# Transformer block: causal attention, shared feed-forward and top-two mixture of experts

A Trainium2 kernel in raw Bass, and a series of changes to it. Each change is traced through the code, then its result is given.

The kernel walks the 4096 tokens in 16 pairs of 128-row tiles; each slot runs attention for one pair, routing and the shared feed-forward units for the pair before it, and the down projection for the pair before that. Normalised rows are scattered by expert into `row_tab`, and padding rows with ids of their own fill the gaps. A second phase takes 72 blocks of 128 rows through a ring of `RING` slots: SP loads `rows`, PE, ACT and DVE compute the expert, and Pool scatters `eo` into `exp_tab` by the ids in the rows. A last loop on SP and DVE adds the two weighted expert outputs of each token to its row loaded from `xs_tab` and stores `out`. Most fp32 matmuls are three products of high and low parts, and all order between engines comes from named counting semaphores.

## The inputs

The reference program's inputs, by name, type and shape:

~~~text
L0_attn_x: float32 [4, 1024, 256]
L0_attn_qkv: float32 [256, 768]
L0_attn_o_proj: float32 [256, 256]
L0_attn_gamma: float32 [256]
L0_attn_beta: float32 [256]
L0_ffn_gate_w: float32 [8, 256]
L0_ffn_shared_gate_w: float32 [1, 256]
L0_ffn_shared_gate_up_w: float32 [1408, 256]
L0_ffn_shared_down_w: float32 [256, 704]
L0_ffn_w13: float32 [8, 352, 256]
L0_ffn_w2: float32 [8, 256, 176]
~~~

## The kernel

This version passes the check below. Parts that the changes do not touch are left out, as marked.

~~~python
import math
import concourse.bass as bass
from concourse import mybir
B, S, D = 4, 1024, 256
T = B * S
P = 128
NP = T // (2 * P)
SLOTS = S // (2 * P)
KD = D // P
F = 704
UNITS = 6
NE = 8
FE = 176
FH = FE // 2
ROWS = T + P
RW = 2 * D + 2
SPARE = 2 * NE
NBLK = (2 * T + NE * (P - 1)) // P + 1
RING = 4
EPS = 1e-5
SCALE = 1.0 / math.sqrt(D)
UP = 1024.0
MASKED = -1e30
def program(nc, x, wqT, wkT, wvT, wo, gamma_beta, router, wgu, wsd, w13, w2, out):
    dt = mybir.dt
    f32, f32r, f16, bf16, i32 = dt.float32, dt.float32r, dt.float16, dt.bfloat16, dt.int32
    ALU, ACT, AX = mybir.AluOpType, mybir.ActivationFunctionType, mybir.AxisListType
    ds = bass.ds
    row_tab = nc.dram_tensor("row_tab", ((NE * ROWS + (SPARE - NE) * P), RW), f16, kind="Internal").ap()
    exp_tab = nc.dram_tensor("exp_tab", (2 * T + SPARE * P, D), f32, kind="Internal").ap()
    xs_tab = nc.dram_tensor("xs_tab", (T, D), f32, kind="Internal").ap()
    top = [-(-nc.sbuf_base // 64) * 64]
    size = {f32: 4, f32r: 4, f16: 2, bf16: 2, i32: 4}
    def place(name, shape, dtype, at=None):
        n = size[dtype]
        for d in shape[1:]:
            n *= d
        where = top[0] if at is None else at
        if at is None:
            top[0] += -(-n // 32) * 32
        return nc.alloc_sbuf_tensor_at(name, shape, dtype, offset=where)
# ... lines 42 to 46 left out
    p32 = place("p32", [P, S], f32)
    p16 = place("p16", [P, 2, S], f16)
    pT = place("pT", [P, 2, 2 * SLOTS, P], f32r)
    base_ffn = top[0]
    yT = place("yT", [P, 2, KD, 2 * P], f32r)
    hT = place("hT", [P, 2, UNITS, 2 * P], f32r)
    x_in = place("x_in", [P, 2, 2, D], f32)
    xz = place("xz", [P, 2, 2, D], f32)
    x1 = place("x1", [P, 4, 2, D], f32)
    n32 = place("n32", [P, 2, D], f32)
    n16 = place("n16", [P, 2, 2, D], f16)
    y16 = place("y16", [P, 2, 2, 2, RW], f16)
    xg = place("xg", [P, KD, 2 * P], f32)
    th = place("th", [P, 2, 2 * P], f32)
    h32 = place("h32", [P, 2, 2 * P], f32)
    stage = place("stage", [P, 3, F], f32)
    wA = place("wA", [P, 2, KD, D], f32r)
# ... lines 64 to 123 left out
    at = [base_att]
    def later(name, shape, dtype, room):
        n = size[dtype]
        for d in shape[1:]:
            n *= d
        t = place(name, shape, dtype, at=at[0])
        at[0] += -(-n // 32) * 32
        assert at[0] <= room
        return t
    rows = later("rows", [P, RING, RW], f16, base_ffn)
    rT = later("rT", [P, 2, 2, KD, P], f32r, base_ffn)
    eth = later("eth", [P, 2, FE], f32, base_ffn)
    eh = later("eh", [P, 2, FE], f32, base_ffn)
    ehT = later("ehT", [P, 2, 2, 2, P], f32r, base_ffn)
    eo = later("eo", [P, RING, D], f32, base_ffn)
    pad_rows = later("pad_rows", [P, 2 * D], f16, base_ffn)
    pad_ids = later("pad_ids", [P, SPARE], i32, base_ffn)
    at = [base_ffn + 16384]
    tb = later("tb", [1, NBLK, NE], f32, base_ffn + 24576)
    tbb = later("tbb", [1, NBLK, NE], f32, base_ffn + 24576)
    tw = later("tw", [1, 4, NBLK], f32, base_ffn + 24576)
    at = [base_ffn]
    cx = later("cx", [P, RING, 3, 2, D], f32, base_ffn + 24576)
    scores = nc.alloc_psum_tensor("scores", [P, 2 * 512], f32)
    banks = [scores[:, 0:512], scores[:, 512:1024]]
    banks += [nc.alloc_psum_tensor(f"bank{i}", [P, 512], f32)[:, :] for i in range(2, 8)]
    s_banks = banks[0:2]
    t_banks = banks[2:4]
    o_bank, x_bank = banks[4], banks[7]
    g_banks = banks[5:7]
    sems = {}
    def sem(name):
        if name not in sems:
            sems[name] = nc.alloc_semaphore(name)
        return sems[name]
    def wait(e, name, n):
        if isinstance(n, int) and n <= 0:
            return
        e.wait_ge(sem(name), n)
    def chained(e, name, per, n):
        count = [0]
        def link(ins):
            count[0] += 1
            ins.then_inc(sem(name), 1)
            wait(e, name, n * per + count[0])
        return link, count
    def bc(ap, n):
        return ap.rearrange("p (a o) -> p a o", o=1).to_broadcast([P, ap.shape[1], n])
    def products(pe, dst, lhs, rhs, first=True, last=True):
        for n, (a, b) in enumerate(((0, 0), (0, 1), (1, 0))):
            ins = pe.matmul(dst, lhs(a), rhs(b), start=first and n == 0, stop=last and n == 2)
        return ins
    def slots(e, slot):
        for j in range(SLOTS):
            slot(0, j)
        with e.Fori(1, B) as b:
            for j in range(SLOTS):
                slot(b, j)
# ... lines 182 to 188 left out
    N_FFN = len(chunks)
# ... lines 190 to 194 left out
    NW = len(chunks)
# ... lines 196 to 199 left out
    def halves(n, hl):
        dst = chunks[n][1](hl)
        return dst.rearrange("p (k n) -> p k n", k=1) if len(dst.shape) == 2 else dst
    turns = {0: range(0, N_FFN), 1: range(N_FFN, N_FFN + 3), 2: range(N_FFN + 3, N_FFN + 6),
             3: range(N_FFN + 6, N_W13)}
    with nc.Block() as block:
        @block.sync
        def _(sp):
            def first_row(pair):
                return pair * 2 * P if isinstance(pair, int) else sp.snap(pair * 2 * P)
# ... lines 210 to 224 left out
            def load_chunk(n):
                wait(sp, "w_split", n - 2)
                rows_ = staged(n).shape[0]
                sp.dma_start(staged(n), chunks[n][0].rearrange("(k p) n -> p k n", p=rows_)
                             ).then_inc(sem(f"w_loaded{n % 3}"), 16)
# ... lines 230 to 232 left out
            def slot(b, j):
                s = b * SLOTS + j
                load_x((s + 2) % NP, j % 2, ("xz_done", s + 1))
                if not isinstance(s, int) or s >= 2:
                    store_xs(b, j)
                if s in turns if isinstance(s, int) else False:
                    while chunk[0] < min(turns[s].stop + 3, N_W13):
                        load_chunk(chunk[0])
                        chunk[0] += 1
            def store_xs(b, j):
                p2 = b * SLOTS + j - 2
                row = first_row(p2)
                wait(sp, "xs_done", 2 * p2 + 2)
                sp.dma_start(xs_tab[ds(row, 2 * P), :].rearrange("(t p) d -> p t d", p=P),
                             x1[:, (j + 2) % 4, :, :]).then_inc(sem(f"xs_stored{j % 2}"), 16)
            slots(sp, slot)
            for j in (0, 1):
                store_xs(B, j)
            for n in range(N_W13, NW):
                load_chunk(n)
            def store_pads(n, row):
                sp.dma_start(row_tab[ds(row, P), 0:2 * D], pad_rows[:, :]).then_inc(sem("pads_stored"), 16)
                sp.dma_start(row_tab[ds(row, P), 2 * D:RW], pad_ids[:, n:n + 1].bitcast(f16)
                             ).then_inc(sem("pads_stored"), 16)
            sp.wait_ge(sem("pad_rows_built"), 1)
            for n in range(NE, SPARE):
                store_pads(n, NE * ROWS + (n - NE) * P)
            sp.wait_ge(sem("pad_ready"), 1)
            for n in range(NE):
                store_pads(n, sp.value_load(pad_i[0:1, n:n + 1], min_val=0, max_val=NE * ROWS - P))
            sp.wait_ge(sem("pads_stored"), 32 * SPARE)
            sp.wait_ge(sem("table_done"), 1)
            for par in (0, 1):
                sp.wait_ge(sem(f"rows_stored{par}"), 64 * (NP // 2))
            def load_rows(n, u):
                r = sp.value_load(tab_r[0:1, ds(n, 1)], min_val=0, max_val=NE * ROWS + (SPARE - NE - 1) * P)
                wait(sp, f"scattered{u}", n * 4 - 4 * u)
                sp.dma_start(rows[:, u, :], row_tab[ds(r, P), :]).then_inc(sem(f"rows_loaded{u}"), 16)
            sp.wait_ge(sem("vlo_done"), NP + 1)
            for u in range(RING):
                load_rows(u, u)
            with sp.Fori(1, NBLK // RING) as i:
                for u in range(RING):
                    load_rows(i * RING + u, u)
            sp.wait_ge(sem("xs_done"), 2 * NP)
            for par in (0, 1):
                sp.wait_ge(sem(f"xs_stored{par}"), 16 * (NP // 2))
            for u in range(RING):
                sp.wait_ge(sem(f"scattered{u}"), 16 * (NBLK // RING))
            def load_parts(pair, u, *waits):
                own = [first_row(pair), first_row(pair), first_row(pair + T // (2 * P))]
                for w in waits:
                    wait(sp, *w)
                for k, src in enumerate((xs_tab, exp_tab, exp_tab)):
                    sp.dma_start(cx[:, u, k, :, :],
                                 src[ds(own[k], 2 * P), :].rearrange("(t p) d -> p t d", p=P)
                                 ).then_inc(sem(f"parts_loaded{u}"), 16)
            def store_out(pair, u):
                row = first_row(pair)
                sp.wait_ge(sem("combined"), pair + 1)
                sp.dma_start(out[ds(row, 2 * P), :].rearrange("(t p) d -> p t d", p=P),
                             cx[:, u, 0, :, :]).then_inc(sem(f"out_stored{u}"), 16)
            for u in range(RING):
                load_parts(u, u)
            with sp.Fori(0, NP // RING - 1) as i:
                for u in range(RING):
                    store_out(i * RING + u, u)
                for u in range(RING):
                    load_parts(i * RING + RING + u, u, (f"out_stored{u}", i * 16 + 16))
            for u in range(RING):
                store_out(NP - RING + u, u)
            for u in range(RING):
                sp.wait_ge(sem(f"out_stored{u}"), 16 * (NP // RING))
        @block.tensor
        def _(pe):
            X16 = x_bank.bitcast(f16)
            def qk(b, j, a):
                s = b * SLOTS + j
                wait(pe, "qlo_done", s + 1)
# ... lines 312 to 326 left out
                    if c + w == n:
                        ins = pe.matmul(s_banks[c // 512][:, w - 2 * P:w], identr[:, :], mask[:, a, :],
                                        start=False, stop=True)
                ins.then_inc(sem("qk_done"), 1)
            def down(b, j, t):
                p = b * SLOTS + j - 2
                wait(pe, "hlo_done", (UNITS - 1) * (p + 1))
                wait(pe, "hlast_done", p + 1)
                wait(pe, "hhi_done", UNITS * p + UNITS)
                wait(pe, "pThi_done" if t == 0 else "pTlo_done", min(2 * (p + 2), 2 * NP) if isinstance(p, int) else 2 * (p + 2))
                if p == NP - 1 if isinstance(p, int) else False:
                    pe.wait_ge(sem("xs_done"), 2 * NP - 2)
                for k in range(UNITS):
                    q0 = 64 if k == UNITS - 1 else 0
                    ins = products(pe, t_banks[t][:, 0:D],
                                   lambda hl: hT[q0:P, hl, k, t * P:(t + 1) * P],
                                   lambda hl: wS[q0:P, hl, k, :],
                                   first=k == 0, last=k == UNITS - 1)
                ins.then_inc(sem("down_done"), 1)
# ... lines 346 to 409 left out
            def unit(b, j, u):
                p = b * SLOTS + j - 1
                wait(pe, "yT_done", p + 1)
                wait(pe, "h_done", UNITS * p + u - 1)
                g = g_banks[u % 2]
                for i in range(1 if u == UNITS - 1 else 2):
# ... lines 416 to 453 left out
            def slot(b, j, last=False):
                s = b * SLOTS + j
                known = isinstance(s, int)
                if not last:
                    qk(b, j, 0)
                if not known or s >= 2:
                    down(b, j, 0)
                    down(b, j, 1)
                if not known or s >= 1:
                    transpose_y(b, j)
                if not last:
                    transpose_p(b, j, 0)
                if not known or s >= 1:
                    logits(b, j)
                if not last:
                    pv(b, j, 0)
                    qk(b, j, 1)
                    transpose_x(b, j)
                if not known or s >= 1:
                    if known and s == 1:
                        pe.wait_ge(sem("w_split"), N_FFN)
                    unit(b, j, 0)
                    unit(b, j, 1)
                if not last:
                    transpose_p(b, j, 1)
                if not known or s >= 1:
                    prefix(b, j)
                    unit(b, j, 2)
                    unit(b, j, 3)
                if not last:
                    q_proj(b, j)
                    pv(b, j, 1)
                    v_proj(b, j)
                if not known or s >= 1:
                    unit(b, j, 4)
                    unit(b, j, 5)
            slots(pe, slot)
            slot(B, 0, last=True)
            pe.wait_ge(sem("prefix_read"), NP)
            pe.matmul(s_banks[0][:, 0:NE], ones[:, :], cum[:, (NP - 1) % 2, 2, :], start=True, stop=True
                      ).then_inc(sem("count_done"), 1)
            down(B, 1, 0)
            down(B, 1, 1)
            def rows_T(n, u, m):
                wait(pe, f"rows_loaded{u}", (m + 1) * 16)
                wait(pe, "rT_done", n - 1)
                for hl in range(2):
                    for k in range(KD):
                        o = hl * 256 + k * P
                        ins = pe.transpose(banks[u % 2].bitcast(f16)[:, o:o + P],
                                           rows[:, u, hl * D + k * P:hl * D + (k + 1) * P], ident16[:, :])
                ins.then_inc(sem("rT_tp"), 1)
            def expert_gu(n, u):
                e_ = pe.value_load(tab_e[0:1, ds(n, 1)], min_val=0, max_val=NE - 1)
                wait(pe, "rT_done", n + 1)
                wait(pe, "eh_done", n - 1)
                for k in range(KD):
                    ins = products(pe, banks[2 + u % 2][:, 0:2 * FE], lambda hl: rT[:, u % 2, hl, k, :],
                                   lambda hl: wE[:, hl, ds(e_, 1), k, :].rearrange("p a n -> p (a n)"),
                                   first=k == 0, last=k == KD - 1)
                ins.then_inc(sem("egu_done"), 1)
            def inner_T(n, u):
                wait(pe, "eh_done", n + 1)
                wait(pe, "ehT_done", n - 1)
                for c in range(2):
                    ins = pe.transpose(banks[4 + u % 2][0:FH, c * P:(c + 1) * P],
                                       eh[:, u % 2, c * FH:(c + 1) * FH], identf[:, :])
                ins.then_inc(sem("ehT_tp"), 1)
            def expert_down(n, u):
                e_ = pe.value_load(tab_e[0:1, ds(n, 1)], min_val=0, max_val=NE - 1)
                wait(pe, "ehT_done", n + 1)
                wait(pe, "eo_done", n - 1)
                for c in range(2):
                    ins = products(pe, banks[6 + u % 2][:, 0:D], lambda hl: ehT[0:FH, u % 2, hl, c, :],
                                   lambda hl: w2s[0:FH, hl, ds(e_, 1), c, :].rearrange("p a n -> p (a n)"),
                                   first=c == 0, last=c == 1)
                ins.then_inc(sem("edown_done"), 1)
            def step(n, u, m):
                known = isinstance(n, int)
                if not known or n + 1 < NBLK:
                    rows_T(n + 1, (u + 1) % RING, m + (u + 1) // RING)
                if not known or n < NBLK:
                    expert_gu(n, u)
                if not known or 0 <= n - 1 < NBLK:
                    inner_T(n - 1, (u - 1) % RING)
                if not known or 0 <= n - 2 < NBLK:
                    expert_down(n - 2, (u - 2) % RING)
            pe.wait_ge(sem("w_split"), NW)
            pe.wait_ge(sem("xs_done"), 2 * NP)
            rows_T(0, 0, 0)
            for n in range(RING):
# ... lines 545 to 551 left out
        def _(act):
# ... lines 553 to 562 left out
            def y_T(b, j):
                p = b * SLOTS + j - 1
                wait(act, "yT_tp", p + 1)
                wait(act, "gu_done", UNITS * p)
                act.activation(yT[:, :, :, :].rearrange("p h k n -> p (h k n)"), X16[:, :], ACT.Copy,
                               scale=1.0 / UP).then_inc(sem("yT_done"), 1)
            def p_T(b, j, a):
# ... lines 570 to 573 left out
                act.activation(pT[:, 0, 0:n, :].rearrange("p k q -> p (k q)"),
                               t_banks[0].bitcast(f16)[:, 0:n * P], ACT.Copy).then_inc(sem("pThi_done"), 1)
            def route_acts(b, j):
                p = b * SLOTS + j - 1
# ... lines 578 to 604 left out
            def unit_tanh(b, j, u):
                p = b * SLOTS + j - 1
                wait(act, "gu_done", UNITS * p + u + 1)
                wait(act, "h_done", UNITS * p + u - 1)
                m = 64 if u == UNITS - 1 else P
                act.activation(th[0:m, u % 2, :], g_banks[u % 2][0:m, 0:256], ACT.Tanh, scale=0.5
                               ).then_inc(sem("th_done"), 1)
            def h_hi(b, j, u):
                p = b * SLOTS + j - 1
                wait(act, "h_done", UNITS * p + u + 1)
                wait(act, "down_done", 2 * p)
                q0 = 64 if u == UNITS - 1 else 0
                act.activation(hT[q0:P, 0, u, :], h32[q0:P, u % 2, :], ACT.Copy).then_inc(sem("hhi_done"), 1)
            def slot(b, j, last=False):
                s = b * SLOTS + j
                behind = not isinstance(s, int) or s >= 1
                if not last:
                    exps(b, j, 0)
                if behind:
                    y_T(b, j)
                if not last:
                    p_T(b, j, 0)
                if behind:
                    route_acts(b, j)
                if not last:
                    exps(b, j, 1)
                    x_gamma(b, j)
                if behind:
                    unit_tanh(b, j, 0)
                    unit_tanh(b, j, 1)
                    h_hi(b, j, 0)
                if not last:
                    x_hi(b, j)
                    p_T(b, j, 1)
                if behind:
                    h_hi(b, j, 1)
                    unit_tanh(b, j, 2)
                    unit_tanh(b, j, 3)
                    h_hi(b, j, 2)
                    h_hi(b, j, 3)
                if not last:
                    q_hi(b, j)
                    v_hi(b, j)
                if behind:
                    unit_tanh(b, j, 4)
                    unit_tanh(b, j, 5)
                    h_hi(b, j, 4)
                    h_hi(b, j, 5)
                if s in turns if isinstance(s, int) else False:
                    for n in turns[s]:
                        split(n)
            def split(n):
                act.wait_ge(sem(f"w_loaded{n % 3}"), 16 * (n // 3 + 1))
                act.activation(halves(n, 0), staged(n), ACT.Copy).then_inc(sem("w_hi"), 1)
# ... lines 659 to 668 left out
            slot(B, 0, last=True)
            act.wait_ge(sem("vlo_done"), NP + 1)
            for n in range(N_W13, NW):
                split(n)
            def step(n, u):
                known = isinstance(n, int)
                if not known or n + 1 < NBLK:
                    wait(act, "rT_tp", n + 2)
                    wait(act, "egu_done", n)
                    v = (u + 1) % 2
                    act.activation(rT[:, v, :, :, :].rearrange("p h k n -> p (h k n)"),
                                   banks[v].bitcast(f16)[:, 0:512], ACT.Copy, scale=1.0 / UP
                                   ).then_inc(sem("rT_done"), 1)
                if not known or 0 <= n < NBLK:
                    wait(act, "egu_done", n + 1)
                    wait(act, "eh_done", n - 1)
                    act.activation(eth[:, u % 2, :], banks[2 + u % 2][:, 0:FE], ACT.Tanh, scale=0.5
                                   ).then_inc(sem("eth_done"), 1)
                if not known or 0 <= n - 1 < NBLK:
                    v = (u - 1) % 2
                    wait(act, "ehT_tp", n)
                    wait(act, "edown_done", n - 2)
                    act.activation(ehT[0:FH, v, 0, :, :].rearrange("p k n -> p (k n)"), banks[4 + v][0:FH, 0:256],
                                   ACT.Copy).then_inc(sem("ehThi_done"), 1)
# ... lines 693 to 701 left out
        def _(dve):
            X16 = x_bank.bitcast(f16)
            ts, tt, stt = dve.tensor_scalar, dve.tensor_tensor, dve.scalar_tensor_tensor
            def x_stats(b, j, k=2):
                q = b * SLOTS + j + k
                par = (j + k) % 2
                loads = (b * SLOTS + (j + k) - par) * 8 + 16
                wait(dve, f"x_loaded{par}", loads)
                link, n = chained(dve, "xstat_steps", 2, q)
                dve.bn_stats(st[:, 0, :], x_in[:, par, 0, :])
                link(dve.bn_stats(st[:, 1, :], x_in[:, par, 1, :]))
                wait(dve, "xn_done", q - 1)
                dve.memset(idle_dve[:, :], 0.0)
                dve.bn_aggr(mv1[:, par, 0, :], st[:, 0, :])
                link(dve.bn_aggr(mv1[:, par, 1, :], st[:, 1, :]))
                assert n[0] == 2
                wait(dve, "xpow_done", q)
                ts(b1[:, 0, :], mv1[:, par, :, 1], EPS, None, ALU.add)
                ts(b1[:, 1, :], mv1[:, par, :, 1], (1 + EPS) / UP / UP, EPS * EPS / UP / UP, ALU.mult, ALU.add
                   ).then_inc(sem("xbase_done"), 1)
            def x_norm(b, j):
# ... lines 723 to 743 left out
            def q_lo(b, j):
                q = b * SLOTS + j + 1
                wait(dve, "qhi_done", q + 1)
                flat = lambda hl: qT[:, hl, (j + 1) % 2, :, :].rearrange("p k n -> p (k n)")
                tt(flat(1), x_bank[:, :], flat(0).bitcast(f32), ALU.subtract).then_inc(sem("qlo_done"), 1)
            def v_lo(b, j):
                q = b * SLOTS + j + 1
                c = ((j + 1) % SLOTS) * 2
                wait(dve, "vhi_done", q + 1)
                flat = lambda hl: vp[:, hl, c:c + 2, :].rearrange("p k n -> p (k n)")
                tt(flat(1), x_bank[:, :], flat(0).bitcast(f32), ALU.subtract).then_inc(sem("vlo_done"), 1)
            def row_max(b, j, a):
                g = (b * SLOTS + j) * 2 + a
# ... lines 757 to 762 left out
            def p_lo(b, j, a):
                g = (b * SLOTS + j) * 2 + a
                n = (2 * j + a + 1) * P
                wait(dve, "pexp_done", g + 1)
                tt(p16[:, 1, 0:n], p32[:, 0:n], p16[:, 0, 0:n], ALU.subtract).then_inc(sem("plo_done"), 1)
            def pT_lo(b, j, a):
                g = (b * SLOTS + j) * 2 + a
# ... lines 770 to 772 left out
                dve.tensor_copy(pT[:, 1, 0:n, :].rearrange("p k q -> p (k q)"),
                                t_banks[1].bitcast(f16)[:, 0:n * P]).then_inc(sem("pTlo_done"), 1)
            def attended(b, j, a):
                s = b * SLOTS + j
# ... lines 777 to 781 left out
                wait(dve, "xz_done", s + 1)
                if not isinstance(s, int):
                    dve.wait_ge(sem(f"xs_stored{par}"), (s - 4 - par) * 8 + 16)
                elif s >= 4:
                    dve.wait_ge(sem(f"xs_stored{par}"), ((s - 4) // 2 + 1) * 16)
                stt(x1[:, ring, a, :], o_bank[:, a * D:(a + 1) * D], rinv[:, a:a + 1], xz[:, par, a, :],
                    ALU.mult, ALU.add).then_inc(sem("x1_done"), 1)
                wait(dve, "x1_done", g + 1)
                dve.bn_stats(st[:, 2 + a, :], x1[:, ring, a, :]).then_inc(sem("st2_done"), 1)
                wait(dve, "st2_done", g + 1)
                dve.memset(idle_dve[:, :], 0.0)
                dve.bn_aggr(mv2[:, par, a, :], st[:, 2 + a, :]).then_inc(sem("mv2_done"), 1)
                if a == 1:
                    wait(dve, "mv2_done", g + 1)
                    wait(dve, "ypow_done", s)
                    ts(b2[:, :], mv2[:, par, :, 1], EPS, 1.0 / UP / UP, ALU.add, ALU.mult
                       ).then_inc(sem("ybase_done"), 1)
            def y_norm(b, j):
# ... lines 800 to 820 left out
            def shared_sum(b, j, t):
                p = b * SLOTS + j - 2
                wait(dve, "down_done", 2 * p + t + 1)
                row = x1[:, (j + 2) % 4, t, :]
                stt(row, t_banks[t][:, 0:D], sg[:, j % 2, t:t + 1], row, ALU.mult, ALU.add
                    ).then_inc(sem("xs_done"), 1)
            ROUTE = 18
# ... lines 828 to 838 left out
            def route_b(b, j):
# ... lines 840 to 860 left out
                link(tt(cum[:, par, 1, :], cum[:, par, 0, :], mk[:, 0, :], ALU.add))
                tt(cum[:, par, 2, :], cum[:, par, 1, :], mk[:, 1, :], ALU.add).then_inc(sem("mask_done"), 1)
                assert c[0] == ROUTE, c[0]
            def route_c(b, j):
# ... lines 865 to 877 left out
            def unit_h(b, j, u):
                p = b * SLOTS + j - 1
                g = g_banks[u % 2]
                m = 64 if u == UNITS - 1 else P
                wait(dve, "th_done", UNITS * p + u + 1)
                wait(dve, "hlo_done", (UNITS - 1) * p + max(u - 1, 0))
                wait(dve, "hhi_done", UNITS * p + u - 1)
                up = g[64:P, 0:256] if u == UNITS - 1 else g[:, 256:512]
                a = th[64:P, 1, :] if u == UNITS - 1 else th[:, u % 2, :]
                stt(a, th[0:m, u % 2, :], 1.0, g[0:m, 0:256], ALU.add, ALU.mult).then_inc(sem("ha_done"), 1)
                wait(dve, "ha_done", UNITS * p + u + 1)
                stt(h32[P - m:P, u % 2, :], a, 0.5, up, ALU.mult, ALU.mult).then_inc(sem("h_done"), 1)
            def last_lo(b, j):
                p = b * SLOTS + j - 1
                wait(dve, "hhi_done", UNITS * (p + 1))
                u = UNITS - 1
                tt(hT[64:P, 1, u, :], h32[64:P, u % 2, :], hT[64:P, 0, u, :].bitcast(f32), ALU.subtract
                   ).then_inc(sem("hlast_done"), 1)
            def split(n):
                dve.wait_ge(sem("w_hi"), n + 1)
                tt(halves(n, 1), staged(n), halves(n, 0).bitcast(f32), ALU.subtract).then_inc(sem("w_split"), 1)
            def slot(b, j, last=False):
                s = b * SLOTS + j
                known = isinstance(s, int)
                behind, behind2 = not known or s >= 1, not known or s >= 2
                if not last:
                    row_max(b, j, 0)
                if behind:
                    y_norm(b, j)
                if behind2:
                    shared_sum(b, j, 0)
                    shared_sum(b, j, 1)
                if not last:
                    p_lo(b, j, 0)
                    x_norm(b, j)
                    pT_lo(b, j, 0)
                if behind:
                    route_a(b, j)
                if not last:
                    attended(b, j, 0)
                    row_max(b, j, 1)
                if behind:
                    y_rows(b, j)
                    route_b(b, j)
                if not last:
                    p_lo(b, j, 1)
                    x_sum(b, j)
                if behind:
                    unit_h(b, j, 0)
                    unit_h(b, j, 1)
                if not last:
                    pT_lo(b, j, 1)
                if behind:
                    route_c(b, j)
                    unit_h(b, j, 2)
                    unit_h(b, j, 3)
                if not last:
                    q_lo(b, j)
                    attended(b, j, 1)
                    v_lo(b, j)
                if behind:
                    unit_h(b, j, 4)
                    unit_h(b, j, 5)
                if not last:
                    x_stats(b, j)
                if behind:
                    last_lo(b, j)
                if s in turns if isinstance(s, int) else False:
                    for n in turns[s]:
                        split(n)
            dve.memset(half[:, :], -0.5)
            dve.memset(ones[:, :], 1.0)
            dve.memset(cum[:, :, :, :], 0.0).then_inc(sem("dconst_done"), 1)
            x_stats(0, -2)
            dve.wait_ge(sem("gam_loaded"), 32)
            ts(gam[:, 0, :], gam_in[:, 0, :], 1.0 / UP, None, ALU.mult)
            dve.tensor_copy(gam[:, 1, :], gam_in[:, 1, :])
            dve.tensor_copy(wR[:, 0, :, :], r_in[:, :, :]).then_inc(sem("gam_done"), 1)
# ... lines 956 to 963 left out
            for n in range(2):
                dve.wait_ge(sem("wprod_hi"), n + 1)
                w = (wA, wV)[n]
                flat = lambda hl: w[:, hl, :, :].rearrange("p k n -> p (k n)")
                tt(flat(1), banks[n][:, :], flat(0).bitcast(f32), ALU.subtract).then_inc(sem("wprod_split"), 1)
            x_sum(0, -1)
            q_lo(0, -1)
# ... lines 971 to 977 left out
            cnt, nb, cb_, base_ = tc[:, 0, :], tc[:, 1, :], tc[:, 2, :], tc[:, 3, :]
            dve.wait_ge(sem("xz_done"), NP + 1)
            link(dve.tensor_copy(cnt, s_banks[0][:, 0:NE]))
            link(ts(tc[:, 4, :], cnt, float(P - 1), None, ALU.add))
# ... lines 982 to 990 left out
            link(tt(tc[:, 8, :], cnt, eoff[:, 0, :], ALU.add))
            dve.tensor_copy(pad_i[0:1, :], tc[0:1, 8, :]).then_inc(sem("pad_ready"), 1)
            link(ts(tc[:, 9, :], nb, -float(P), float(ROWS), ALU.mult, ALU.add))
            blk_b = blk[0:1, :].rearrange("p (n o) -> p n o", o=1).to_broadcast([1, NBLK, NE])
            ends_b = src[0:1, :].rearrange("p (o e) -> p o e", o=1).to_broadcast([1, NBLK, NE])
            gain_b = tc[0:1, 9, :].rearrange("p (o e) -> p o e", o=1).to_broadcast([1, NBLK, NE])
            link(tt(tb[:, :, :], blk_b, ends_b, ALU.is_ge))
            link(dve.tensor_reduce(tw[:, 0, :], tb[:, :, 0:NE - 1], AX.X, ALU.add))
            link(tt(tbb[:, :, :], tb[:, :, :], gain_b, ALU.mult))
            link(dve.tensor_reduce(tw[:, 1, :], tbb[:, :, 0:NE - 1], AX.X, ALU.add))
            link(ts(tc[:, 10, :], src, -float(P), float(NE * ROWS), ALU.mult, ALU.add))
            link(stt(tw[:, 2, :], tw[:, 1, :], tc[0:1, 10, NE - 1:NE], tb[:, :, NE - 1], ALU.subtract, ALU.mult))
            link(tt(tw[:, 1, :], tw[:, 1, :], tw[:, 2, :], ALU.subtract))
            link(stt(tw[:, 1, :], blk[:, :], float(P), tw[:, 1, :], ALU.mult, ALU.add))
            dve.tensor_copy(tab_e[:, :], tw[:, 0, :])
            dve.tensor_copy(tab_r[:, :], tw[:, 1, :]).then_inc(sem("table_done"), 1)
            shared_sum(B, 1, 0)
            shared_sum(B, 1, 1)
            for n in range(N_W13, NW):
                split(n)
            def step(n, u):
                known = isinstance(n, int)
                if not known or 0 <= n < NBLK:
                    wait(dve, "eth_done", n + 1)
                    g = banks[2 + u % 2]
                    wait(dve, "ehT_tp", n - 1)
                    stt(eth[:, u % 2, :], eth[:, u % 2, :], 1.0, g[:, 0:FE], ALU.add, ALU.mult
                        ).then_inc(sem("ea_done"), 1)
                    wait(dve, "ea_done", n + 1)
                    stt(eh[:, u % 2, :], eth[:, u % 2, :], 0.5, g[:, FE:2 * FE], ALU.mult, ALU.mult
                        ).then_inc(sem("eh_done"), 1)
                if not known or 0 <= n - 1 < NBLK:
                    v = (u - 1) % 2
                    wait(dve, "ehThi_done", n)
                    flat = lambda hl: ehT[0:FH, v, hl, :, :].rearrange("p k n -> p (k n)")
                    tt(flat(1), banks[4 + v][0:FH, 0:256], flat(0).bitcast(f32), ALU.subtract
                       ).then_inc(sem("ehT_done"), 1)
                if not known or 0 <= n - 2 < NBLK:
                    r = (u - 2) % RING
                    wait(dve, "edown_done", n - 1)
                    if known:
                        wait(dve, f"scattered{r}", ((n - 2) // RING) * 16)
                    else:
                        dve.wait_ge(sem(f"scattered{r}"), (n - 2 - r) * 4)
                    dve.tensor_copy(eo[:, r, :], banks[6 + r % 2][:, 0:D]).then_inc(sem("eo_done"), 1)
            dve.wait_ge(sem("xs_done"), 2 * NP)
            for n in range(RING):
                step(n, n)
            with dve.Fori(1, NBLK // RING - 1) as i:
                for u in range(RING):
                    step(i * RING + u, u)
            for n in range(NBLK - RING, NBLK + 2):
                step(n, n % RING)
            def combine(pair, u, i):
                dve.wait_ge(sem(f"parts_loaded{u}"), i * 48 + 48)
                for k in range(2):
                    for t in range(2):
                        row = cx[:, u, 0, t, :]
                        w = wts[:, ds(pair, 1), k, t:t + 1].rearrange("p a t -> p (a t)")
                        ins = stt(row, cx[:, u, 1 + k, t, :], w, row, ALU.mult, ALU.add)
                    ins.then_inc(sem("combine_half" if k == 0 else "combined"), 1)
                    if k == 0:
                        dve.wait_ge(sem("combine_half"), pair + 1)
            with dve.Fori(0, NP // RING) as i:
                for u in range(RING):
                    combine(i * RING + u, u, i)
        @block.gpsimd
        def _(pool):
            def x_pow(b, j, k):
                q = b * SLOTS + j + k
                par = (j + k) % 2
                wait(pool, "xbase_done", q + 1)
                wait(pool, "xn_done", q - 1)
                pool.tensor_tensor(r1[:, par, :, :], b1[:, :, :],
                                   half[:, :].rearrange("p (a t) -> p a t", a=2), ALU.pow
                                   ).then_inc(sem("xpow_done"), 1)
# ... lines 1067 to 1074 left out
            def x_lo(b, j):
# ... lines 1076 to 1078 left out
                pool.tensor_tensor(xT[:, 1, :, c:c + 2 * P], xg[:, :, :], xT[:, 0, :, c:c + 2 * P].bitcast(f32),
                                   ALU.subtract).then_inc(sem("xlo_done"), 1)
            def y_pow(b, j):
                p = b * SLOTS + j - 1
                par = (j + 1) % 2
                wait(pool, "ybase_done", p + 1)
                pool.tensor_tensor(r2[:, par, :], b2[:, :], half[:, 0:2], ALU.pow).then_inc(sem("ypow_done"), 1)
            def y_lo(b, j):
                p = b * SLOTS + j - 1
                par = (j + 1) % 2
                wait(pool, "y16hi_done", p + 1)
                pool.tensor_tensor(y16[:, par, 0, :, D:2 * D], n32[:, :, :], y16[:, par, 0, :, 0:D], ALU.subtract
                                   ).then_inc(sem("y16lo_done"), 1)
            def h_lo(b, j, u):
                p = b * SLOTS + j - 1
                if u == UNITS - 2:
                    wait(pool, "dest_done", p + 1)
                    wait(pool, "rows_ready", p + 1)
                wait(pool, "hhi_done", UNITS * p + u + 1)
                pool.tensor_tensor(hT[:, 1, u, :], h32[:, u % 2, :], hT[:, 0, u, :].bitcast(f32),
                                   ALU.subtract).then_inc(sem("hlo_done"), 1)
            def scatter(b, j):
                p = b * SLOTS + j - 1
                par = (j + 1) % 2
                for k in range(2):
                    for t in range(2):
                        pool.indirect_dma_start(
                            out=row_tab, out_offset=bass.IndirectOffsetOnAxis(ap=di[:, par, k, t:t + 1], axis=0),
                            in_=y16[:, par, k, t, :], in_offset=None
                        ).then_inc(sem(f"rows_stored{par}"), 16)
            def slot(b, j, last=False):
                s = b * SLOTS + j
                behind = not isinstance(s, int) or s >= 1
                if behind:
                    y_pow(b, j)
                    y_lo(b, j)
                if not last:
                    x_pow(b, j, 1)
                    x_pool(b, j)
                if behind:
                    h_lo(b, j, 0)
                if not last:
                    x_lo(b, j)
                if behind:
                    for u in range(1, UNITS - 1):
                        h_lo(b, j, u)
                    scatter(b, j)
            pool.memset(identf[:, :], 0.0)
            pool.memset(maskf[:, :, :], 0.0)
            pool.memset(upf[:, :], 1.0)
            pool.memset(idle[:, :], 0.0).then_inc(sem("pconst"), 1)
            pool.wait_ge(sem("pconst"), 1)
            pool.affine_select(out=identf[:, :], in_=identf[:, :], compare_op=ALU.not_equal, fill=1.0, base=0,
                               pattern=[[-1, P]], channel_multiplier=1).then_inc(sem("consts_built"), 1)
            for a in range(2):
                pool.affine_select(out=maskf[:, a, a * P:(a + 1) * P], in_=maskf[:, a, a * P:(a + 1) * P],
                                   compare_op=ALU.is_ge, fill=MASKED, base=0, pattern=[[-1, P]],
                                   channel_multiplier=1)
            pool.affine_select(out=upf[:, :], in_=upf[:, :], compare_op=ALU.is_gt, fill=0.0, base=0,
                               pattern=[[1, P]], channel_multiplier=-1).then_inc(sem("consts_built"), 2)
            pool.wait_ge(sem("dconst_done"), 1)
            x_pow(0, -1, 1)
            x_pool(0, -1)
            pool.iota(idtab[:, :, :, :], [[2 * P, NP], [T, 2], [P, 2]], base=0, channel_multiplier=1)
            pool.iota(w8[:, :, :], [[0, 2], [-1, NE]], base=NE, channel_multiplier=0,
                      allow_small_or_imprecise_dtypes=True)
            pool.iota(eoff[:, :, :], [[0, 2], [ROWS, NE]], base=0, channel_multiplier=0,
                      allow_small_or_imprecise_dtypes=True)
            pool.iota(blk[:, :], [[1, NBLK]], base=0, channel_multiplier=0, allow_small_or_imprecise_dtypes=True
                      ).then_inc(sem("tables_built"), 1)
            x_lo(0, -1)
            slots(pool, slot)
            slot(B, 0, last=True)
            pool.wait_ge(sem("vlo_done"), NP + 1)
            pool.memset(pad_rows[:, :], 0.0)
            pool.iota(pad_ids[:, :], [[P, SPARE]], base=2 * T, channel_multiplier=1
                      ).then_inc(sem("pad_rows_built"), 1)
            def scatter_block(n, u):
                wait(pool, "eo_done", n + 1)
                wait(pool, "idle_done", n)
                pool.tensor_tensor(idle[:, :], half[:, 0:2], half[:, 0:2], ALU.add).then_inc(sem("idle_done"), 1)
                pool.indirect_dma_start(
                    out=exp_tab,
                    out_offset=bass.IndirectOffsetOnAxis(ap=rows[:, u, :].bitcast(i32)[:, D:D + 1], axis=0),
                    in_=eo[:, u, :], in_offset=None).then_inc(sem(f"scattered{u}"), 16)
            for u in range(RING):
                scatter_block(u, u)
            with pool.Fori(1, NBLK // RING) as i:
                for u in range(RING):
                    scatter_block(i * RING + u, u)
            for u in range(RING):
                pool.wait_ge(sem(f"scattered{u}"), 16 * (NBLK // RING))
def kernel(**inputs):
    import numpy as np
# ... lines 1173 to 1191 left out
    args = [nc.dram_tensor(n, v.shape, mybir.dt.from_np(v.dtype), kind="ExternalInput").ap()
            for n, v in arrays.items()]
    out = nc.dram_tensor("out", (T, D), mybir.dt.float32, kind="ExternalOutput").ap()
# ... lines 1195 to 1198 left out
~~~

## The check

Each version is built for the chip and then run in the instruction-level simulator with its race detector on. The run must end, and the outputs must be finite and agree with the reference within bounds. A version can fail by a data race (a PSUM bank conflict among them), a semaphore race, a deadlock, NaN or inf, wrong values, a read of memory that it has not written, or a refusal by the build. The simulator fills memory that was never written with NaN and refuses most reads of bytes that still belong to an earlier tile.

## Change 1, to the kernel above

~~~diff
--- before.py
+++ after.py
@@ -998,10 +998,9 @@
             link(dve.tensor_reduce(tw[:, 0, :], tb[:, :, 0:NE - 1], AX.X, ALU.add))
             link(tt(tbb[:, :, :], tb[:, :, :], gain_b, ALU.mult))
             link(dve.tensor_reduce(tw[:, 1, :], tbb[:, :, 0:NE - 1], AX.X, ALU.add))
-            link(ts(tc[:, 10, :], src, -float(P), float(NE * ROWS), ALU.mult, ALU.add))
-            link(stt(tw[:, 2, :], tw[:, 1, :], tc[0:1, 10, NE - 1:NE], tb[:, :, NE - 1], ALU.subtract, ALU.mult))
+            link(stt(tw[:, 1, :], blk[:, :], float(P), tw[:, 1, :], ALU.mult, ALU.add))
+            link(stt(tw[:, 2, :], tw[:, 1, :], tc[0:1, 8, NE - 1:NE], tb[:, :, NE - 1], ALU.subtract, ALU.mult))
             link(tt(tw[:, 1, :], tw[:, 1, :], tw[:, 2, :], ALU.subtract))
-            link(stt(tw[:, 1, :], blk[:, :], float(P), tw[:, 1, :], ALU.mult, ALU.add))
             dve.tensor_copy(tab_e[:, :], tw[:, 0, :])
             dve.tensor_copy(tab_r[:, :], tw[:, 1, :]).then_inc(sem("table_done"), 1)
             shared_sum(B, 1, 0)
~~~

The change reorders the `tw` chain so that every block past the last expert's end takes its row from `tc[0:1, 8, NE - 1:NE]`, with one link fewer. Two things are to be checked: whether `tab_r` gives every such block rows of `row_tab` that have been written, and whether `scatter_block` calls in flight together write different `exp_tab` rows.

A block past the end gets row 7 × 4224 plus the last expert's count, at most 4096, so its rows end by 33791, inside `row_tab`. `store_pads` for n = 7 writes exactly those 128 rows, and SP waits for `pads_stored` 512 before `load_rows`. The rows are written.

Those rows carry the ids 2T + 896 to 2T + 1023. The 8192 routed rows need at most 64 - 1 + 8 = 71 of 72 blocks. If the last expert's count has a remainder, its final block ends in those ids and the next block repeats them; if not, at most 70 are used, and blocks 70 and 71 are identical. Either way blocks 70 and 71 share ids.

`scatter_block` waits for `eo_done`, and the `eo` copy of block n waits for the scatter of block n - 4. PE also runs `rows_T` of block n + 3, whose load waits for the scatter of block n - 1, ahead of `expert_down` of block n. For blocks 69 to 71 there is no block n + 3, so the scatters of blocks 68 to 71 have no wait between them. The Trainium skill ("DMA: Bandwidth & Descriptors") states that two DMAs on one queue are not ordered. Those that share ids race on `exp_tab`. A chip would take no harm: padding rows are zero, and `load_parts` never reads those rows.

Verdict: it fails with a data race.

Result: the version failed with a data race.

~~~text
RaceCondition: Single-core race (core 0)
WRITE(exp_tab) without proper synchronization with prior op WRITE(exp_tab) that updates scattered0 to 288, but this WRITE only waited on scattered0 >= 272. Both are SDMA packets (numbered per (queue, engine) ring, over the whole run, in the order their producers registered them): prior is packet #132 on SWDGE queue 0 (qPoolDynamic) engine 0; current is packet #133 on SWDGE queue 0 (qPoolDynamic) engine 0: same ring (engine 0), but no packet from #132 up to (not including) #133 carries DMB or WB, and a bit on the later packet itself orders nothing before it. Remedy: DMB or WB on the earlier pac [cut]
[cut]
~~~

## Change 2, to the kernel above

~~~diff
--- before.py
+++ after.py
@@ -1091,11 +1091,14 @@
                                    ).then_inc(sem("y16lo_done"), 1)
             def h_lo(b, j, u):
                 p = b * SLOTS + j - 1
-                if u == UNITS - 2:
+                q0 = 0
+                if u == UNITS - 1:
+                    q0 = 64
+                    wait(pool, "hlo_done", UNITS * p + u)
                     wait(pool, "dest_done", p + 1)
                     wait(pool, "rows_ready", p + 1)
                 wait(pool, "hhi_done", UNITS * p + u + 1)
-                pool.tensor_tensor(hT[:, 1, u, :], h32[:, u % 2, :], hT[:, 0, u, :].bitcast(f32),
+                pool.tensor_tensor(hT[q0:P, 1, u, :], h32[q0:P, u % 2, :], hT[q0:P, 0, u, :].bitcast(f32),
                                    ALU.subtract).then_inc(sem("hlo_done"), 1)
             def scatter(b, j):
                 p = b * SLOTS + j - 1
~~~

The change gives `h_lo` a branch for unit `UNITS - 1` that works on the upper 64 partitions, and moves the waits on `dest_done` and `rows_ready` into that branch. Two things are to be checked: whether `scatter` is still ordered after the writes of `di` and `y16`, and whether `hlo_done` still advances as `down` and `unit_h` count it.

Pool calls `h_lo` for u = 0 and `range(1, UNITS - 1)`, so u never reaches 5, and the waits on `dest_done` and `rows_ready` no longer run. `h_lo` of unit 4, just ahead of `scatter`, still waits for `hhi_done` 6p + 5. ACT raises that in `h_hi` of unit 4, after `route_acts` in its FIFO queue and after `h_done` 6p + 5. DVE raises that in `unit_h` of unit 4, behind `y_norm`, `route_a`, `y_rows`, `route_b` and `route_c`, with units 2 and 3 and their `ha_done` waits in between. That `unit_h` also waits for `hlo_done` 5p + 3, Pool's own `h_lo` of unit 2, issued after `y_lo`. All routing and row work of the pair on the three engines is therefore finished before `scatter` is issued.

For u = 0 to 4, `q0` is 0 and the slices cover the same bytes as `[:, ...]`. Five calls per pair add 5 to `hlo_done`; `down` waits for 5(p + 1) and `unit_h` for 5p + max(u - 1, 0). Both counts still match.

Verdict: it passes the check.

Result: the version passed the check.

## Change 3, to the kernel above

~~~diff
--- before.py
+++ after.py
@@ -16,7 +16,8 @@
 RW = 2 * D + 2
 SPARE = 2 * NE
 NBLK = (2 * T + NE * (P - 1)) // P + 1
-RING = 4
+RING = 8
+PARTS = 4
 EPS = 1e-5
 SCALE = 1.0 / math.sqrt(D)
 UP = 1024.0
@@ -52,6 +53,7 @@
     hT = place("hT", [P, 2, UNITS, 2 * P], f32r)
     x_in = place("x_in", [P, 2, 2, D], f32)
     xz = place("xz", [P, 2, 2, D], f32)
+    base_x1 = top[0]
     x1 = place("x1", [P, 4, 2, D], f32)
     n32 = place("n32", [P, 2, D], f32)
     n16 = place("n16", [P, 2, 2, D], f16)
@@ -135,15 +137,15 @@
     eth = later("eth", [P, 2, FE], f32, base_ffn)
     eh = later("eh", [P, 2, FE], f32, base_ffn)
     ehT = later("ehT", [P, 2, 2, 2, P], f32r, base_ffn)
-    eo = later("eo", [P, RING, D], f32, base_ffn)
     pad_rows = later("pad_rows", [P, 2 * D], f16, base_ffn)
     pad_ids = later("pad_ids", [P, SPARE], i32, base_ffn)
+    eo = place("eo", [P, RING, D], f32, at=base_x1)
     at = [base_ffn + 16384]
     tb = later("tb", [1, NBLK, NE], f32, base_ffn + 24576)
     tbb = later("tbb", [1, NBLK, NE], f32, base_ffn + 24576)
     tw = later("tw", [1, 4, NBLK], f32, base_ffn + 24576)
     at = [base_ffn]
-    cx = later("cx", [P, RING, 3, 2, D], f32, base_ffn + 24576)
+    cx = later("cx", [P, PARTS, 3, 2, D], f32, base_ffn + 24576)
     scores = nc.alloc_psum_tensor("scores", [P, 2 * 512], f32)
     banks = [scores[:, 0:512], scores[:, 512:1024]]
     banks += [nc.alloc_psum_tensor(f"bank{i}", [P, 512], f32)[:, :] for i in range(2, 8)]
@@ -266,7 +268,7 @@
                 sp.wait_ge(sem(f"rows_stored{par}"), 64 * (NP // 2))
             def load_rows(n, u):
                 r = sp.value_load(tab_r[0:1, ds(n, 1)], min_val=0, max_val=NE * ROWS + (SPARE - NE - 1) * P)
-                wait(sp, f"scattered{u}", n * 4 - 4 * u)
+                wait(sp, f"scattered{u}", (n - u) * 16 // RING if isinstance(n, int) else (n - u) * 2)
                 sp.dma_start(rows[:, u, :], row_tab[ds(r, P), :]).then_inc(sem(f"rows_loaded{u}"), 16)
             sp.wait_ge(sem("vlo_done"), NP + 1)
             for u in range(RING):
@@ -292,17 +294,17 @@
                 sp.wait_ge(sem("combined"), pair + 1)
                 sp.dma_start(out[ds(row, 2 * P), :].rearrange("(t p) d -> p t d", p=P),
                              cx[:, u, 0, :, :]).then_inc(sem(f"out_stored{u}"), 16)
-            for u in range(RING):
+            for u in range(PARTS):
                 load_parts(u, u)
-            with sp.Fori(0, NP // RING - 1) as i:
-                for u in range(RING):
-                    store_out(i * RING + u, u)
-                for u in range(RING):
-                    load_parts(i * RING + RING + u, u, (f"out_stored{u}", i * 16 + 16))
-            for u in range(RING):
-                store_out(NP - RING + u, u)
-            for u in range(RING):
-                sp.wait_ge(sem(f"out_stored{u}"), 16 * (NP // RING))
+            with sp.Fori(0, NP // PARTS - 1) as i:
+                for u in range(PARTS):
+                    store_out(i * PARTS + u, u)
+                for u in range(PARTS):
+                    load_parts(i * PARTS + PARTS + u, u, (f"out_stored{u}", i * 16 + 16))
+            for u in range(PARTS):
+                store_out(NP - PARTS + u, u)
+            for u in range(PARTS):
+                sp.wait_ge(sem(f"out_stored{u}"), 16 * (NP // PARTS))
         @block.tensor
         def _(pe):
             X16 = x_bank.bitcast(f16)
@@ -1031,9 +1033,11 @@
                     if known:
                         wait(dve, f"scattered{r}", ((n - 2) // RING) * 16)
                     else:
-                        dve.wait_ge(sem(f"scattered{r}"), (n - 2 - r) * 4)
+                        dve.wait_ge(sem(f"scattered{r}"), (n - 2 - r) * 2)
                     dve.tensor_copy(eo[:, r, :], banks[6 + r % 2][:, 0:D]).then_inc(sem("eo_done"), 1)
             dve.wait_ge(sem("xs_done"), 2 * NP)
+            for par in (0, 1):
+                dve.wait_ge(sem(f"xs_stored{par}"), 16 * (NP // 2))
             for n in range(RING):
                 step(n, n)
             with dve.Fori(1, NBLK // RING - 1) as i:
@@ -1051,9 +1055,9 @@
                     ins.then_inc(sem("combine_half" if k == 0 else "combined"), 1)
                     if k == 0:
                         dve.wait_ge(sem("combine_half"), pair + 1)
-            with dve.Fori(0, NP // RING) as i:
-                for u in range(RING):
-                    combine(i * RING + u, u, i)
+            with dve.Fori(0, NP // PARTS) as i:
+                for u in range(PARTS):
+                    combine(i * PARTS + u, u, i)
         @block.gpsimd
         def _(pool):
             def x_pow(b, j, k):
~~~

The change raises `RING` to 8, places `eo` over `x1`, gives `cx` its own depth `PARTS` of 4, and adjusts the waits and loops to match. Two things are to be checked: whether every access of `x1` has ended before `eo` is written over it, and whether the `scattered{u}` counts in `load_rows` and `step` match one scatter per slot every 8 blocks.

`eo` starts at `base_x1` and takes 8 × 256 × 4 = 8192 bytes, exactly the span of `x1`. `shared_sum` updates `x1` in place, two `xs_done` per pair, and `store_xs` then reads it; `attended` already reuses a slot on the strength of `xs_stored{par}`. Before its first `step` DVE now waits for `xs_done` 32 and for both `xs_stored` counts at 16 × 8 = 128, all 16 stores. SP issues these stores on `xs_done` alone, so they come. `cx` needs 4 × 3 × 2 × 1024 = 24576 bytes, the size of `yT`, `hT`, `x_in` and `xz`, and ends where `eo` begins.

A slot takes one scatter of 16 every 8 blocks, so before block n it stands at 2(n - u). `load_rows` asks for 0 at n = u and for `(n - u) * 2`, 16i, in the loop. In `step` the copied block is n - 2, and `(n - 2 - r) * 2` gives 16i for u of 2 or more and 16(i - 1) for u below 2. Every count is the total of earlier blocks, and 72 = 9 × 8 leaves no remainder.

Verdict: it passes the check.

Result: the version passed the check.

## Change 4, on top of change 3

~~~diff
--- before.py
+++ after.py
@@ -268,7 +268,7 @@
                 sp.wait_ge(sem(f"rows_stored{par}"), 64 * (NP // 2))
             def load_rows(n, u):
                 r = sp.value_load(tab_r[0:1, ds(n, 1)], min_val=0, max_val=NE * ROWS + (SPARE - NE - 1) * P)
-                wait(sp, f"scattered{u}", (n - u) * 16 // RING if isinstance(n, int) else (n - u) * 2)
+                wait(sp, f"scattered{u}", n * 4 - 4 * u)
                 sp.dma_start(rows[:, u, :], row_tab[ds(r, P), :]).then_inc(sem(f"rows_loaded{u}"), 16)
             sp.wait_ge(sem("vlo_done"), NP + 1)
             for u in range(RING):
~~~

The change sets the `scattered{u}` count in `load_rows` to `n * 4 - 4 * u`, in a version where `RING` is 8. Two things are to be checked: whether the count covers the scatter that last took its ids from `rows[:, u, :]`, and whether scatters issued before a given load can bring `scattered{u}` to the count that this load waits for.

In the loop n is 8i + u, and each `scatter_block` adds 16 to `scattered{u}`. The scatter that last took ids from `rows[:, u, :]` is that of block n - 8 and ends at 16i. The new count is 32i, never below 16i, so no ids are overwritten under a scatter.

For block 8, slot 0, the load asks for `scattered0` 32. Before it, slot 0 has scattered block 0 alone, which gives 16. The next 16 belong to block 8 itself.

SP stays at that wait, so `rows_loaded0` stays 16. PE in step 7 calls `rows_T` for block 8, needs 32, and `rT_tp` stays 8. ACT in step 7 waits for `rT_tp` 9 ahead of its tanh, so `eth_done` stays 7. DVE in step 7 waits for `eth_done` 8; its steps 2 to 6 copied blocks 0 to 4, so `eo_done` is 5. Pool waits for `eo_done` 6 at block 5, with block 8's scatter far behind. SP waits for Pool, and the circle is closed.

Verdict: it deadlocks.

Result: the version deadlocked.

~~~text
DeadlockException: Deadlock detected!
simulate(): machine quiescent with 5 timeline(s) still parked — deadlock:
  Core 0: SP waits for PL, PL waits for DVE, DVE waits for ACT, ACT waits for PE, PE waits for SP.
  The program has branches, so an instruction said to be still to come may never run.
  Core 0: SP is stuck at I-9597 (FusedRegOps, just before kernel.py:272): scattered0 (Sem127) is 16 and must be >= 32. PL I-9459 (DMACopy, kernel.py:1164) would add 16, but comes 18 instructions after I-9428, where PL is stuck.
  Core 0: PL is stuck at I-9428 (EventSemaphore, just before kernel.py:1163): eo_done (Sem183) is 5 and must be >= 6. DVE I-8667 (TensorCopy, kernel.py:1037) would add 1, but comes 4 instructions after I-8660, where DVE is stuck; 18 more instructions would add to it.
[cut]
~~~

## Change 5, to the kernel above

~~~diff
--- before.py
+++ after.py
@@ -520,9 +520,9 @@
                                        eh[:, u % 2, c * FH:(c + 1) * FH], identf[:, :])
                 ins.then_inc(sem("ehT_tp"), 1)
             def expert_down(n, u):
-                e_ = pe.value_load(tab_e[0:1, ds(n, 1)], min_val=0, max_val=NE - 1)
                 wait(pe, "ehT_done", n + 1)
                 wait(pe, "eo_done", n - 1)
+                e_ = pe.value_load(tab_e[0:1, ds(n, 1)], min_val=0, max_val=NE - 1)
                 for c in range(2):
                     ins = products(pe, banks[6 + u % 2][:, 0:D], lambda hl: ehT[0:FH, u % 2, hl, c, :],
                                    lambda hl: w2s[0:FH, hl, ds(e_, 1), c, :].rearrange("p a n -> p (a n)"),
@@ -711,7 +711,6 @@
                 dve.bn_stats(st[:, 0, :], x_in[:, par, 0, :])
                 link(dve.bn_stats(st[:, 1, :], x_in[:, par, 1, :]))
                 wait(dve, "xn_done", q - 1)
-                dve.memset(idle_dve[:, :], 0.0)
                 dve.bn_aggr(mv1[:, par, 0, :], st[:, 0, :])
                 link(dve.bn_aggr(mv1[:, par, 1, :], st[:, 1, :]))
                 assert n[0] == 2
@@ -789,7 +788,6 @@
                 wait(dve, "x1_done", g + 1)
                 dve.bn_stats(st[:, 2 + a, :], x1[:, ring, a, :]).then_inc(sem("st2_done"), 1)
                 wait(dve, "st2_done", g + 1)
-                dve.memset(idle_dve[:, :], 0.0)
                 dve.bn_aggr(mv2[:, par, a, :], st[:, 2 + a, :]).then_inc(sem("mv2_done"), 1)
                 if a == 1:
                     wait(dve, "mv2_done", g + 1)
~~~

The change moves the `value_load` of `tab_e` in `expert_down` below its two waits and removes the `idle_dve` memsets ahead of `bn_aggr` in `x_stats` and `attended`. Two things are to be checked: whether `xstat_steps` and `st2_done` alone order `bn_aggr` after the `bn_stats` writes of `st`, and whether `tab_e` is written before the moved load reads it.

In `x_stats` the second `bn_stats` goes through `link`, which raises `xstat_steps` and makes DVE wait for 2q + 1. A call adds 2, as `assert n[0] == 2` checks, so this instruction supplies that count. `st[:, 0, :]` is written one instruction earlier, with the second `bn_stats` in between. In `attended` the `bn_stats` of `st[:, 2 + a, :]` raises `st2_done`, and DVE waits for g + 1 ahead of `bn_aggr`. The Trainium skill ("VectorE: DVE Perf Modes") states that a semaphore or one intervening DVE op each removes the stale same-engine read. The waits order the reads without a memset.

`tab_e` is written by `dve.tensor_copy(tab_e[:, :], tw[:, 0, :])`, ahead of `shared_sum(B, 1, 0)` and `shared_sum(B, 1, 1)` in DVE's queue. PE waits for `xs_done` 2 * NP = 32 before `rows_T(0, 0, 0)`, and the last of these 32 is `shared_sum(B, 1, 1)`. The table is complete before any block step. The move puts the load after `ehT_done` n + 1 and `eo_done` n - 1, still ahead of the products that use `e_`.

Verdict: it passes the check.

Result: the version passed the check.
